# A change to a kernel

A Trainium2 kernel in raw Bass. Each change is traced through the code before it is run; then its result is given, and at the end why.

## The inputs

From the reference program:

~~~python
kernel_name = 'mk_perceiver_d1_seqx_r8_231b06'
~~~

The reference program's inputs, by name, type and shape:

~~~text
x: float32 [64, 64, 128]
ctx_1024: float32 [64, 128, 128]
mask_SxS2_bk1: bool [64, 128]
L0_xattn_Wq: float32 [128, 128]
L0_xattn_Wk: float32 [128, 128]
L0_xattn_Wv: float32 [128, 128]
L0_xattn_wq_h: float32 [128, 8]
L0_xattn_bq_h: float32 [8]
L0_xattn_wk_h: float32 [128, 8]
L0_xattn_bk_h: float32 [8]
L0_xattn_wv_h: float32 [128, 8]
L0_xattn_bv_h: float32 [8]
L0_xattn_Wo: float32 [128, 128]
L0_attn_Wq: float32 [128, 128]
L0_attn_bq: float32 [128]
L0_attn_Wk: float32 [2, 128, 128]
L0_attn_bk: float32 [2, 128]
L0_attn_Wv: float32 [2, 128, 128]
L0_attn_bv: float32 [2, 128]
L0_attn_Wo: float32 [128, 128]
L0_attn_bo: float32 [128]
L0_attn_ln_g: float32 [128]
L0_attn_ln_b: float32 [128]
L0_ffn_ln1_g: float32 [128]
L0_ffn_ln1_b: float32 [128]
L0_ffn_Wqkv: float32 [128, 384]
L0_ffn_Wproj: float32 [128, 128]
L0_ffn_ln2_g: float32 [128]
L0_ffn_ln2_b: float32 [128]
L0_ffn_Wgate: float32 [128, 8]
L0_ffn_W1: float32 [8, 128, 512]
L0_ffn_b1: float32 [8, 512]
L0_ffn_W2: float32 [8, 512, 128]
L0_ffn_b2: float32 [8, 128]
~~~

## The kernel

This version passes the check below. Parts that the changes do not touch are left out, as marked.

~~~python
from contextlib import ExitStack
import concourse.bass as bass
from concourse import mybir
ALU = mybir.AluOpType
ACT = mybir.ActivationFunctionType
F32 = mybir.dt.float32
BF16 = mybir.dt.bfloat16
U32 = mybir.dt.uint32
U8 = mybir.dt.uint8
X = mybir.AxisListType.X
P = 128
D = 128
B, S = 64, 64
KEYS = 128
H, HD = 16, 8
HH = H // 2
HH_DVE = 5
E, CAP = 8, 1024
FF = 512
FC = FF // P
U = 4
GROUPS = B * S // (U * P)
TB = 2
GB = U * TB
EPS = 1e-5
LN_STEPS = 2 * U + 1
SCALE = float(HD) ** -0.5
SLOTS = E * CAP
ZERO_STORES = 4
KV_BANK = (0, 1, 2, 0)
STATE_BANK = ((2, 0), (1, 0))
VW = HD + 1
C_IDENT = 0
C_COS = C_IDENT + P
C_SIN = C_COS + HD // 2
C_NSIN = C_SIN + HD // 2
C_BLOCK = C_NSIN + HD // 2
C_HEAD = C_BLOCK + D
C_RANK = C_HEAD + HH
C_EOFF = C_RANK + E
C_WIDTH = C_EOFF + E
L_IDENT = 0
L_TRI = L_IDENT + P
L_ONES = L_TRI + P
L_CAUSAL = L_ONES + P
L_WIDTH = L_CAUSAL + HH * S
def build_program(nc, t, out):
    xs = nc.dram_tensor("expert_in", [SLOTS, D], F32, kind="Internal").ap()
    ys = nc.dram_tensor("expert_out", [SLOTS, D], F32, kind="Internal").ap()
    x_groups = t["x"].rearrange("(g u w) s d -> g (w s) u d", u=U, w=TB)
    out_groups = out.rearrange("(g u w) s d -> g (w s) u d", u=U, w=TB)
    ctx_groups = t["ctx_1024"].rearrange("(g b) k d -> g k b d", b=GB)
    xs_rows = xs.rearrange("(e p r) d -> e p r d", e=E, p=P)
    ys_rows = ys.rearrange("(e p r) d -> e p r d", e=E, p=P)
    w1_rows = t["w1"]
    w2_rows = t["w2"].rearrange("e (c p) d -> e p c d", p=P)
    with ExitStack() as ctx:
        def sb(name, shape, dt=F32):
            return ctx.enter_context(nc.sbuf_tensor(name, shape, dt))
        names = """const_in weights_in zero_done prep prep_mm prep_cast presets prepared x_in ctx_in
            ln0 z0 z0T_mm ctxT_mm z0T ctxT q0_mm k0_mm v0_mm q0 k0 v0 s0_mm s0_step nmax0 p0 p0T_mm p0T o0_mm o0 y0_mm
            rsum0 x1 ln1 z1 z1T_mm z1T q1_mm q1 kv_mm kv state_mm state_half state o1_mm ln2 n1 n1T_mm n1T y1_mm x1c x2
            ln3 h h_T_mm hT qk_mm qk v_mm vx rope_a rope_b qkr qkT_mm qT kT kx kx_act
            s_mm smax ssub probs pT_mm pT pv_mm rsum attn attnT_mm attnT proj_mm z2 xp ln4 h2n h2g h2 h2T_mm h2T
            logit_mm route shift expd selected pos_mm slots scattered resid saved d_done
            w_in0 w_in1 rows_in0 rows_in1 tok_mm tok hid_mm hid exp_mm expert_out expert_stored
            root0 root1 root2 root3 root4 idx gathered0 gathered1 gather_free partial result result_stored""".split()
        s = {n: ctx.enter_context(nc.semaphore(n)) for n in names}
        cf = sb("const_f32", [P, C_WIDTH])
        cl = sb("const_bf16", [P, L_WIDTH], BF16)
        cl_f32 = sb("const_low_f32", [P, L_WIDTH])
        ident = cf[:, C_IDENT:C_IDENT + P]
# ... lines 73 to 76 left out
        head_mask = cf[:, C_HEAD:C_HEAD + HH]
        rank = cf[:, C_RANK:C_RANK + E]
        eoff = cf[:, C_EOFF:C_EOFF + E]
        ident_l = cl[:, L_IDENT:L_IDENT + P]
        tri_l = cl[:, L_TRI:L_TRI + P]
        ones_l = cl[:, L_ONES:L_ONES + P]
        causal_l = cl[:, L_CAUSAL:L_CAUSAL + HH * S]
# ... lines 84 to 108 left out
        g2 = sb("g2", [P, D])
        b2ln = sb("b2ln", [P, D])
        wgate = sb("wgate", [P, E])
        b1c = sb("b1c", [P, E * FC])
        b2 = sb("b2", [P, E, D])
        zeros = sb("zeros", [P, 2048])
        x_sb = sb("x_sb", [P, U, D])
        ctx_sb = sb("ctx_sb", [P, GB, D])
        ln_parts = sb("ln_parts", [P, 5, U, 6])
# ... lines 118 to 123 left out
        ctxT = sb("ctxT", [P, GB * KEYS])
# ... lines 125 to 128 left out
        smax0 = sb("smax0", [P, U])
        nmax0 = sb("nmax0", [P, U])
# ... lines 131 to 139 left out
        half_state = sb("half_state", [P, 2, TB, 2, D])
        state = sb("state", [P, 2, TB, 2, D])
        z2 = sb("z2", [P, U, D])
        h = sb("h", [P, U, D])
        hT = sb("hT", [P, U * P])
        qk = sb("qk", [P, U, 2 * D])
        rope_a = sb("rope_a", [P, U, 2 * D])
        rope_b = sb("rope_b", [P, U, 2 * D])
        qkr = sb("qkr", [P, U, 2 * D])
        vx = sb("vx", [P, GB, H // 2, 2, VW])
        qblk = sb("qblk", [P, U, 2, P])
# ... lines 151 to 153 left out
        probs = sb("probs", [P, 2, H * S])
        pT = sb("pT", [P, 2, H // 2, P])
        rsum = sb("rsum", [P, U, H])
        attn = sb("attn", [P, U, D])
        attnT = sb("attnT", [P, U * P])
        xp = sb("xp", [P, U, D])
        h2 = sb("h2", [P, U, D])
        h2T = sb("h2T", [P, U * P])
        lg = sb("lg", [P, 2, U, E])
        first = sb("first", [P, 2, U])
# ... lines 164 to 175 left out
        slot = sb("slot", [P, 6, 2, U])
        scatter_idx = sb("scatter_idx", [P, 2, U], U32)
        resid = sb("resid", [P, GROUPS, U, D])
        slots_all = sb("slots_all", [P, GROUPS, 2, U], U32)
        moments_all = sb("moments_all", [P, GROUPS, 2, U])
        gates_all = sb("gates_all", [P, GROUPS, 2, U])
        w1_sb = [sb(f"w1_sb{n}", [P, FF]) for n in range(2)]
        w2_sb = [sb(f"w2_sb{n}", [P, FC, D]) for n in range(2)]
        rows = [b[:, :, :].rearrange("p u (r d) -> p (u r) d", r=2) for b in (rope_a, rope_b)]
        tokT = sb("tokT", [P, 2, 512])
        hid = kx[:, :, :, :, :].rearrange("p (c v) h j k -> p c (v h) (j k)", c=2)
        y_sb = [kv[:, 2 * n:2 * n + 2, :].rearrange("p u (r d) -> p (u r) d", r=4) for n in range(2)]
        gather_idx = [sb(f"gather_idx{n}", [P, 2, U], U32) for n in range(2)]
        gathered = [b[:, :, :].rearrange("p (k v) (r d) -> p k (v r) d", k=2, r=2) for b in (qk, qkr)]
        bank = [ctx.enter_context(nc.psum_tensor(f"bank{n}", [P, 512], F32)) for n in range(8)]
        block = ctx.enter_context(nc.Block())
        def wait_apart(eng, sem, count):
            count = eng.compute_val(count)
            eng.wait_ge(s["weights_in"], 16 * len(LOADS))
            eng.wait_ge(sem, count)
        def wait_past(eng, sem, count):
            if not (isinstance(count, int) and count <= 0):
                eng.wait_ge(sem, count)
        def of_group(kept, g):
            return kept[:, bass.ds(g, 1), :, :].rearrange("p g a b -> p (g a) b")
        def pipeline(eng, iteration):
            iteration(0, None, None)
            iteration(1, 0, None)
            with eng.Fori(0, GROUPS - 2) as g:
                iteration(g + 2, g + 1, g)
            iteration(None, GROUPS - 1, GROUPS - 2)
            iteration(None, None, GROUPS - 1)
        def run(step, g, *more):
            if g is not None:
                step(g, *more)
        def over_tiles(ap, width):
            return ap.unsqueeze(1).broadcast_to([P, U, width])
        def per_tile(b):
            return b[:, :].rearrange("p (u n) -> p u n", u=U)
        LOADS = [(cf[:, :], t["const_f32"]), (cl_f32[:, :], t["const_low"]),
# ... lines 216 to 225 left out
        def _(sp):
            for dst, src in LOADS:
                sp.dma_start(dst, src).then_inc(s["weights_in"], 16)
            sp.dma_start(ctx_sb[:, :, :], ctx_groups[0]).then_inc(s["ctx_in"], 16)
            sp.dma_start(x_sb[:, :, :], x_groups[0]).then_inc(s["x_in"], 16)
            with sp.Fori(0, GROUPS - 1) as g:
                sp.wait_ge(s["ctxT_mm"], (g + 1) * 2)
                sp.dma_start(ctx_sb[:, :, :], ctx_groups[bass.ds(g + 1, 1)].rearrange("a k b d -> (a k) b d"))\
                    .then_inc(s["ctx_in"], 16)
                sp.wait_ge(s["x1"], (g + 1) * U)
                sp.dma_start(x_sb[:, :, :], x_groups[bass.ds(g + 1, 1)].rearrange("a k b d -> (a k) b d"))\
                    .then_inc(s["x_in"], 16)
            def load_expert(e, n, wait_rows=False):
                w_in, rows_in = (s["w_in0"], s["w_in1"])[n], (s["rows_in0"], s["rows_in1"])[n]
                sp.dma_start(w1_sb[n][:, :], w1_rows[bass.ds(e, 1)].rearrange("a p f -> (a p) f"))\
                    .then_inc(w_in, 16)
                sp.dma_start(w2_sb[n][:, :, :], w2_rows[bass.ds(e, 1)].rearrange("a p c d -> (a p) c d"))\
                    .then_inc(w_in, 16)
                sp.dma_start(rows[n], xs_rows[bass.ds(e, 1)].rearrange("a p r d -> (a p) r d"))\
                    .then_inc(rows_in, 16)
            def store_expert(e, n):
                sp.wait_ge(s["expert_out"], (e + 1) * 2)
                sp.dma_start(ys_rows[bass.ds(e, 1)].rearrange("a p r d -> (a p) r d"), y_sb[n])\
                    .then_inc(s["expert_stored"], 16)
                sp.wait_ge(s["expert_stored"], (e + 1) * 16)
            sp.wait_ge(s["scattered"], (GROUPS * U * 2 + ZERO_STORES) * 16)
            for n in range(2):
                load_expert(n, n)
            with sp.Fori(0, E // 2 - 1) as i:
                for n in range(2):
                    store_expert(i * 2 + n, n)
                    load_expert(i * 2 + (n + 2), n)
            for n in range(2):
                store_expert(E - 2 + n, n)
            with sp.Fori(0, GROUPS) as g:
                sp.wait_ge(s["result"], (g + 1) * U)
                sp.dma_start(out_groups[bass.ds(g, 1)].rearrange("a p u d -> (a p) u d"),
                             resid[:, bass.ds(g, 1), :, :].rearrange("p a u d -> p (a u) d"))\
                    .then_inc(s["result_stored"], 16)
            sp.wait_ge(s["result_stored"], GROUPS * 16)
        @block.gpsimd
        def _(pool):
            pool.memset(zeros[:, :], 0.0).then_inc(s["zero_done"], 1)
            pool.wait_ge(s["zero_done"], 1)
            for n in range(ZERO_STORES):
                pool.dma_start(xs.rearrange("(n p r) d -> n p (r d)", n=ZERO_STORES, p=P)[n], zeros[:, :])\
                    .then_inc(s["scattered"], 16)
            pool.memset(qblk[:, :, :, :], 0.0).then_inc(s["presets"], 1)
            pool.memset(vx[:, :, :, :, :], 0.0).then_inc(s["presets"], 1)
            pool.memset(count[:, :, :], 0.0).then_inc(s["presets"], 1)
            pool.memset(xp[:, :, :], 0.0).then_inc(s["resid"], 1)
            pool.memset(minus_half[:, :, :], -0.5).then_inc(s["presets"], 1)
            pool.wait_ge(s["presets"], 4)
            pool.memset(vx[0:S, :, :, 0, HD:VW], 1.0).then_inc(s["presets"], 1)
            pool.memset(vx[S:P, :, :, 1, HD:VW], 1.0).then_inc(s["presets"], 1)
            pool.wait_ge(s["weights_in"], 16 * len(LOADS))
            pool.wait_ge(s["prepared"], 1)
            pool.wait_ge(s["scattered"], ZERO_STORES * 16)
            def root(g, ln, steps, first, many, done):
                pool.wait_ge(ln, (g + 1) * steps)
                pool.tensor_tensor(rstd[:, first:first + many, :], var_eps[:, first:first + many, :],
                                   minus_half[:, 0:many, :], ALU.pow).then_inc(done, 1)
# ... lines 288 to 291 left out
            def b_rope(g):
                pool.wait_ge(s["qk"], (g + 1) * 2)
                halves = qk[:, :, :].rearrange("p u (c k f) -> p (u c) k f", k=2, f=4)
                crossed = rope_b[:, :, :].rearrange("p u (c k f) -> p (u c) k f", k=2, f=4)
                for k, table in ((0, nsin), (1, sin)):
                    pool.tensor_tensor(crossed[:, :, k, :], halves[:, :, 1 - k, :],
                                       table.unsqueeze(1).broadcast_to([P, U * 2 * H, 4]), ALU.mult)\
                        .then_inc(s["rope_b"], 1)
            def c_norm(g):
                pool.wait_ge(s["h2n"], (g + 1) * U)
                pool.tensor_tensor(h2[:, :, :], h2[:, :, :], over_tiles(g2[:, :], D), ALU.mult)\
                    .then_inc(s["h2g"], 1)
                pool.wait_ge(s["h2g"], g + 1)
                pool.tensor_tensor(h2[:, :, :], h2[:, :, :], over_tiles(b2ln[:, :], D), ALU.add)\
                    .then_inc(s["h2"], 1)
            def c_residual(g):
                pool.wait_ge(s["xp"], g + 1)
                pool.tensor_tensor(of_group(resid, g), of_group(resid, g), xp[:, :, :], ALU.add)\
                    .then_inc(s["resid"], 1)
            def c_scatter(g, k):
                if k == 0:
                    wait_apart(pool, s["slots"], g + 1)
                    pool.wait_ge(s["h2"], g + 1)
                for u in range(U):
                    pool.indirect_dma_start(
                        xs, bass.IndirectOffsetOnAxis(scatter_idx[:, k, u:u + 1], 0), h2[:, u, :], None,
                        bounds_check=SLOTS - 1, oob_is_err=False).then_inc(s["scattered"], 16)
            def iteration(a, b, c):
                run(root, a, s["ln0"], LN_STEPS, 0, 1, s["root0"])
                run(root, b, s["ln3"], LN_STEPS + 1, 3, 2, s["root3"])
                run(root, c, s["ln4"], LN_STEPS, 5, 1, s["root4"])
                run(b_rope, b)
                run(c_norm, c)
                run(c_residual, c)
                run(c_scatter, c, 0)
                run(root, a, s["ln1"], LN_STEPS, 1, 1, s["root1"])
                run(a_offset, a)
                run(c_scatter, c, 1)
                run(root, a, s["ln2"], LN_STEPS, 2, 1, s["root2"])
            pipeline(pool, iteration)
            pool.wait_ge(s["expert_stored"], E * 16)
            with pool.Fori(0, GROUPS // 2) as i:
                for n in range(2):
                    pool.wait_ge(s["gather_free"], i * 2 + (n + 1))
                    pool.tensor_copy(gather_idx[n][:, :, :],
                                     slots_all[:, bass.ds(i * 2 + n, 1), :, :].rearrange("p a k u -> p (a k) u"))\
                        .then_inc(s["idx"], 1)
                    wait_apart(pool, s["idx"], i * 2 + (n + 1))
                    for k in range(2):
                        for u in range(U):
                            pool.indirect_dma_start(
                                gathered[n][:, k, u, :], None, ys,
                                bass.IndirectOffsetOnAxis(gather_idx[n][:, k, u:u + 1], 0))\
                                .then_inc((s["gathered0"], s["gathered1"])[n], 16)
        @block.scalar
        def _(act):
            act.wait_ge(s["weights_in"], 16 * len(LOADS))
            act.wait_ge(s["prepared"], 1)
            act.wait_ge(s["presets"], 6)
            def a_context(g, n):
                act.wait_ge(s["ctxT_mm"], g * 2 + n + 1)
                act.activation(ctxT[:, n * 512:(n + 1) * 512], bank[n][:, :], ACT.Copy).then_inc(s["ctxT"], 1)
            def a_z0T(g):
                act.wait_ge(s["z0T_mm"], g + 1)
                act.activation(zT[:, :], bank[2][:, :], ACT.Copy).then_inc(s["z0T"], 1)
            def a_keys(g, n):
                act.wait_ge(s["k0_mm"], g * 2 + n + 1)
# ... lines 359 to 403 left out
            def b_exp(g, u):
                act.wait_ge(s["ssub"], g * U + u + 1)
                act.activation(probs[:, u % 2, :], probs[:, u % 2, :], ACT.Exp, scale=SCALE)\
                    .then_inc(s["probs"], 1)
            def b_probs_T(g, u, n):
                act.wait_ge(s["pT_mm"], (g * U + u) * 2 + n + 1)
                act.activation(pT[:, u % 2, 4 * n:4 * n + 4, :],
                               bank[5][:, :].rearrange("p (j t) -> p j t", j=4), ACT.Copy).then_inc(s["pT"], 1)
            def c_attnT(g):
                act.wait_ge(s["attnT_mm"], g + 1)
                act.activation(attnT[:, :], bank[7][:, :], ACT.Copy).then_inc(s["attnT"], 1)
            def c_h2T(g):
                act.wait_ge(s["h2T_mm"], g + 1)
                act.activation(h2T[:, :], bank[7][:, :], ACT.Copy).then_inc(s["h2T"], 1)
            def c_gates(g):
                act.wait_ge(s["expd"], g * 2 + 1)
                act.activation(expd[:, :, :], shifted[:, :, :], ACT.Exp).then_inc(s["expd"], 1)
            def iteration(a, b, c):
                run(a_context, a, 0)
                run(a_context, a, 1)
                run(c_attnT, c)
                run(a_z0T, a)
                run(b_hT, b)
                run(a_keys, a, 0)
                run(a_keys, a, 1)
                run(a_queries, a)
                run(c_h2T, c)
                run(b_qkT, b)
                run(b_keys, b, 0)
                run(b_keys, b, 1)
                run(a_softmax, a)
                run(a_p0T, a)
                run(c_gates, c)
                run(a_values, a)
                run(b_exp, b, 0)
                run(a_z1T, a)
                run(b_exp, b, 1)
                run(b_probs_T, b, 0, 0)
                run(b_probs_T, b, 0, 1)
                run(b_exp, b, 2)
                run(b_probs_T, b, 1, 0)
                run(a_q1, a)
                run(b_probs_T, b, 1, 1)
                run(b_exp, b, 3)
                run(b_probs_T, b, 2, 0)
                run(b_probs_T, b, 2, 1)
                run(b_probs_T, b, 3, 0)
                run(b_probs_T, b, 3, 1)
                run(a_n1T, a)
            pipeline(act, iteration)
            with act.Fori(0, E) as e:
                for c in range(2):
                    for f in range(FC):
                        wait_apart(act, s["hid_mm"], e * (2 * FC) + c * FC + f + 1)
                        act.activation(hid[:, c, f, :], bank[2 + f][:, :], ACT.Gelu,
                                       bias=b1c[:, bass.ds(e * FC + f, 1)]).then_inc(s["hid"], 1)
        @block.vector
        def _(dve):
            dve.wait_ge(s["weights_in"], 16 * len(LOADS))
            dve.tensor_reduce(wo_sum[:, :], wo_heads[:, :, :].rearrange("p h d -> p d h"), X, ALU.add)\
                .then_inc(s["prep"], 1)
            dve.tensor_copy(cl[:, :], cl_f32[:, :]).then_inc(s["prep_cast"], 1)
            dve.tensor_copy(fill[:, :], mask_u8[:, :]).then_inc(s["prep_cast"], 1)
            dve.wait_ge(s["prep_cast"], 2)
            dve.tensor_scalar(keep[:, :], fill[:, :], -1.0, 1.0, ALU.mult, ALU.add).then_inc(s["prep_cast"], 1)
            dve.wait_ge(s["prep_cast"], 3)
            dve.tensor_scalar(fill[:, :], fill[:, :], -1e9 / SCALE, None, ALU.mult).then_inc(s["prep"], 1)
            dve.tensor_tensor(wq1[:, :], wq1[:, :], ident, ALU.add).then_inc(s["prep"], 1)
            for k in range(4):
                dve.tensor_tensor(wkv[:, k * D:(k + 1) * D], wkv[:, k * D:(k + 1) * D], ident, ALU.add)\
                    .then_inc(s["prep_cast"], 1)
            dve.tensor_scalar(wo1_g[:, :], wo1[:, :], cols[:, 0:1], None, ALU.mult).then_inc(s["prep"], 1)
            dve.tensor_scalar(wqkv_g[:, :], wqkv[:, :], cols[:, 2:3], None, ALU.mult).then_inc(s["prep"], 1)
            for n in range(2):
                dve.tensor_scalar(bcols[:, n, :], ident, 0.0, cols[:, 2 * n + 1:2 * n + 2], ALU.mult, ALU.add)\
                    .then_inc(s["prep_cast"], 1)
            dve.wait_ge(s["prep_mm"], 1)
            dve.tensor_copy(xw[:, :, :], bank[0][:, 0:3 * HD].rearrange("p (c d) -> p c d", c=3))\
                .then_inc(s["prep"], 1)
            dve.tensor_copy(bqk[:, :], bank[1][:, 0:2 * D]).then_inc(s["prep"], 1)
            dve.tensor_copy(bv[0:S, :], bank[1][0:S, 2 * D:2 * D + D // 2]).then_inc(s["prep_cast"], 1)
            dve.tensor_copy(bv[S:P, :], bank[1][S:P, 2 * D + D // 2:3 * D]).then_inc(s["prep"], 1)
            dve.wait_ge(s["prep_cast"], 10)
            dve.tensor_tensor(c1[:, :], bank[2][:, 0:D], bo1[:, :], ALU.add).then_inc(s["prep"], 1)
            dve.wait_ge(s["prep"], 9)
            dve.memset(smax0[:, :], 0.0).then_inc(s["d_done"], 1)
            dve.memset(rsum0[:, :], 0.0).then_inc(s["prepared"], 1)
            dve.memset(nmax0[:, :], 0.0).then_inc(s["gather_free"], 2)
            dve.wait_ge(s["presets"], 6)
            def stats(g, n, sem, src, steps=LN_STEPS):
                at = 5 if n == 4 else n
                for u in range(U):
                    dve.bn_stats(ln_parts[:, n, u, :], src(u)).then_inc(sem, 1)
                wait_apart(dve, sem, g * steps + U)
                for u in range(U):
                    dve.bn_aggr(mv[:, n, u, :], ln_parts[:, n, u, :]).then_inc(sem, 1)
                dve.wait_ge(sem, g * steps + 2 * U)
                dve.tensor_scalar(var_eps[:, at, :], mv[:, n, :, 1], EPS, None, ALU.add).then_inc(sem, 1)
            def normalise(dst, n, k, src, sem):
                for u in range(U):
                    dve.tensor_scalar(dst[:, u, :], src(u), mv[:, n, u, 0:1], rstd[:, k, u:u + 1],
                                      ALU.subtract, ALU.mult).then_inc(sem, 1)
            def x2_tile(g, u):
                return resid[:, bass.ds(g, 1), u, :].rearrange("p a d -> p (a d)")
# ... lines 508 to 527 left out
                dve.tensor_scalar(nmax0[:, :], smax0[:, :], -SCALE, None, ALU.mult).then_inc(s["nmax0"], 1)
# ... lines 529 to 601 left out
                dve.tensor_tensor(qkr[:, :, :], rope_a[:, :, :], rope_b[:, :, :], ALU.add).then_inc(s["qkr"], 1)
# ... lines 603 to 644 left out
            def c_xp(g):
                dve.wait_ge(s["proj_mm"], g + 1)
                dve.wait_ge(s["resid"], g + 1)
                dve.wait_ge(s["z2"], (g + 1) * U)
                dve.tensor_tensor(xp[:, :, :], per_tile(bank[7]), z2[:, :, :], ALU.add).then_inc(s["xp"], 1)
                dve.wait_ge(s["xp"], g + 1)
                stats(g, 4, s["ln4"], lambda u: xp[:, u, :])
            def c_norm(g):
                dve.wait_ge(s["root4"], g + 1)
                dve.wait_ge(s["scattered"], g * (U * 2 * 16) + ZERO_STORES * 16)
                normalise(h2, 4, 5, lambda u: xp[:, u, :], s["h2n"])
            route_steps = 25
            step = [0]
            def link(g, ins):
                step[0] += 1
                ins.then_inc(s["route"], 1)
                dve.wait_ge(s["route"], g * route_steps + step[0])
            def over_experts(ap):
                return ap.unsqueeze(2).broadcast_to([P, U, E])
            def c_select(g):
# ... lines 665 to 682 left out
            def c_slots(g):
# ... lines 684 to 697 left out
                                          ALU.mult, ALU.add))
                link(g, dve.tensor_tensor(slot[:, 4, :, :], slot[:, 2, :, :], slot[:, 3, :, :], ALU.add))
                dve.tensor_copy(scatter_idx[:, :, :], slot[:, 4, :, :]).then_inc(s["slots"], 1)
                dve.tensor_copy(of_group(slots_all, g), slot[:, 2, :, :])
                dve.wait_ge(s["expd"], (g + 1) * 2)
                link(g, dve.tensor_reduce(esum[:, :], expd[:, :, 0:E], X, ALU.add))
                link(g, dve.reciprocal(gate[:, 0, :], esum[:, :]))
# ... lines 705 to 708 left out
            def iteration(a, b, c):
                run(b_stats, b)
                run(a_stats0, a)
                run(c_z2, c)
                run(b_norm, b)
                run(a_norm0, a)
                run(c_xp, c)
                run(b_qk, b, 0)
                run(b_qk, b, 1)
                run(b_rope, b)
                run(c_norm, c)
                run(b_values, b)
                run(b_rope_sum, b)
                run(a_v0, a)
                run(a_softmax, a)
                run(b_keys, b, 0)
                run(b_keys, b, 1)
                run(c_select, c)
                run(a_rsum0, a)
                run(c_slots, c)
                run(b_shift, b, 0)
                run(a_x1, a)
                run(a_norm1, a)
                run(b_shift, b, 1)
                run(a_kv, a, 0)
                run(b_shift, b, 2)
                run(a_kv, a, 1)
                run(b_attention, b, 0)
                run(a_kv, a, 2)
                run(a_kv, a, 3)
                run(b_attention, b, 1)
                run(b_shift, b, 3)
                run(a_state, a, 0)
                run(a_state, a, 1)
                run(b_attention, b, 2)
                run(a_stats2, a)
                run(b_attention, b, 3)
                run(a_norm2, a)
                run(a_x2, a)
            pipeline(dve, iteration)
            with dve.Fori(0, E // 2) as i:
                for n in range(2):
                    for c in range(2):
                        dve.wait_ge(s["tok_mm"], i * 4 + (2 * n + c + 1))
                        dve.tensor_copy(tokT[:, c, :], bank[c][:, :]).then_inc(s["tok"], 1)
                    for c in range(2):
                        dve.wait_ge(s["exp_mm"], i * 4 + (2 * n + c + 1))
                        dve.tensor_tensor(y_sb[n][:, 4 * c:4 * c + 4, :], per_tile(bank[6 + c]),
                                          b2[:, bass.ds(i * 2 + n, 1), :].broadcast_to([P, 4, D]), ALU.add)\
                            .then_inc(s["expert_out"], 1)
            with dve.Fori(0, GROUPS // 2) as i:
                for n in range(2):
                    dve.wait_ge((s["gathered0"], s["gathered1"])[n], (i + 1) * (U * 2 * 16))
                    for k in range(2):
                        for u in range(U):
                            acc = resid[:, bass.ds(i * 2 + n, 1), u, :].rearrange("p a d -> p (a d)")
                            if k == 1:
                                dve.wait_ge(s["partial"], i * (2 * U) + (n * U + u + 1))
                            ins = dve.scalar_tensor_tensor(
                                out=acc, in0=gathered[n][:, k, u, :],
                                scalar=gates_all[:, bass.ds(i * 2 + n, 1), k, u:u + 1].rearrange("p a u -> p (a u)"),
                                in1=acc, op0=ALU.mult, op1=ALU.add)
                            ins.then_inc(s["partial"] if k == 0 else s["result"], 1)
                    dve.wait_ge(s["result"], i * (2 * U) + (n + 1) * U)
                    dve.memset(smax0[:, :], 0.0).then_inc(s["gather_free"], 1)
        @block.tensor
        def _(pe):
            pe.wait_ge(s["weights_in"], 16 * len(LOADS))
            for k in range(3):
                pe.matmul(bank[0][:, k * HD:(k + 1) * HD], xw_T[:, k, :], xw_h[:, k, :], start=True, stop=True)
            pe.wait_ge(s["prep_cast"], 9)
            pe.matmul(bank[1][:, 0:3 * D], bcols[:, 1, :], wqkv[:, :], start=True, stop=True)
            pe.matmul(bank[2][:, 0:D], bcols[:, 0, :], wo1[:, :], start=True, stop=True).then_inc(s["prep_mm"], 1)
            pe.wait_ge(s["prepared"], 1)
            pe.wait_ge(s["presets"], 6)
            def transposes(dst, src, sem, ready, counts):
                for u in range(U):
# ... lines 786 to 794 left out
            def a_z0T(g):
                transposes(bank[2], z, s["z0T_mm"], s["z0"], g * U)
# ... lines 797 to 817 left out
            def a_p0T(g):
                transposes(bank[2], p0, s["p0T_mm"], s["p0"], g * U)
# ... lines 820 to 832 left out
            def a_z1T(g):
                transposes(bank[2], z, s["z1T_mm"], s["z1"], g * U)
# ... lines 835 to 868 left out
            def a_n1T(g):
                transposes(bank[1], z, s["n1T_mm"], s["n1"], g * U)
# ... lines 871 to 942 left out
            def c_h2T(g):
                pe.wait_ge(s["h2"], g + 1)
                for u in range(U):
                    mm = pe.transpose(bank[7][:, u * P:(u + 1) * P], h2[:, u, :], ident)
                mm.then_inc(s["h2T_mm"], 1)
# ... lines 948 to 964 left out
            def iteration(a, b, c):
                run(a_context, a, 0)
                run(a_context, a, 1)
                run(c_attnT, c)
                run(c_project, c)
                run(a_z0T, a)
                run(a_keys, a, 0)
                run(a_keys, a, 1)
                run(b_hT, b)
                run(b_qk, b, 0)
                run(b_qk, b, 1)
                run(b_values, b)
                run(a_queries, a)
                run(a_v0, a)
                run(c_h2T, c)
                run(c_logits, c)
                run(a_scores, a)
                run(b_qkT, b)
                run(a_p0T, a)
                run(a_values, a)
                run(c_count, c)
                run(b_scores, b, 0)
                run(a_y0, a)
                run(a_z1T, a)
                run(b_scores, b, 1)
                run(b_probs_T, b, 0, 0)
                run(a_kv, a, 0)
                run(b_probs_T, b, 0, 1)
                run(a_kv, a, 1)
                run(b_scores, b, 2)
                run(b_attend, b, 0)
                run(a_kv, a, 2)
                run(b_probs_T, b, 1, 0)
                run(a_kv, a, 3)
                run(b_probs_T, b, 1, 1)
                run(a_q1, a)
                run(b_scores, b, 3)
                run(b_attend, b, 1)
                run(a_states, a, 0)
                run(b_probs_T, b, 2, 0)
                run(b_probs_T, b, 2, 1)
                run(a_states, a, 1)
                run(b_attend, b, 2)
                run(b_probs_T, b, 3, 0)
                run(a_read_states, a)
                run(b_probs_T, b, 3, 1)
                run(b_attend, b, 3)
                run(a_n1T, a)
                run(a_y1, a)
            pipeline(pe, iteration)
            with pe.Fori(0, E // 2) as i:
                for n in range(2):
                    pe.wait_ge((s["w_in0"], s["w_in1"])[n], (i + 1) * 32)
                    pe.wait_ge((s["rows_in0"], s["rows_in1"])[n], (i + 1) * 16)
                    for c in range(2):
                        for r in range(4):
                            mm = pe.transpose(bank[c][:, r * P:(r + 1) * P], rows[n][:, 4 * c + r, :], ident)
                        mm.then_inc(s["tok_mm"], 1)
                    for c in range(2):
                        pe.wait_ge(s["tok"], i * 4 + (2 * n + c + 1))
# ... lines 1025 to 1036 left out
def constants():
# ... lines 1038 to 1047 left out
    f[:, C_HEAD:C_HEAD + HH] = (p[:, None] // HD) % HH == np.arange(HH)[None, :]
    f[:, C_RANK:C_RANK + E] = E - np.arange(E)
    f[:, C_EOFF:C_EOFF + E] = np.arange(E) * CAP - 1
    b = np.zeros((P, L_WIDTH), np.float32)
    b[:, L_IDENT:L_IDENT + P] = np.eye(P)
    b[:, L_TRI:L_TRI + P] = p[:, None] <= p[None, :]
    b[:, L_ONES:L_ONES + P] = 1.0
# ... lines 1055 to 1057 left out
def kernel(**inputs):
# ... lines 1059 to 1097 left out
    t = {
        n: nc.dram_tensor("in_" + n, list(v.shape), mybir.dt.from_np(v.dtype), kind="ExternalInput").ap()
        for n, v in arrays.items()}
    out = nc.dram_tensor("out", [B, S, D], F32, kind="ExternalOutput").ap()
# ... lines 1102 to 1105 left out
~~~

## The check

Each version is built for the chip and then run in the instruction-level simulator with its race detector on. The run must end, and the outputs must be finite and agree with the reference within bounds. A version can fail by a data race, a semaphore race, a deadlock, NaN or inf, wrong values, a read of memory that it has not written, or a refusal by the build. The simulator fills memory that was never written with NaN and refuses most reads of bytes that still belong to an earlier tile.

## Change 1, to the kernel above

~~~diff
--- before.py
+++ after.py
@@ -26,7 +26,10 @@
 LN_STEPS = 2 * U + 1
 SCALE = float(HD) ** -0.5
 SLOTS = E * CAP
+TOKENS = B * S
 ZERO_STORES = 4
+ROW = D + 1
+EMPTY = 65536.0
 KV_BANK = (0, 1, 2, 0)
 STATE_BANK = ((2, 0), (1, 0))
 VW = HD + 1
@@ -38,33 +41,36 @@
 C_HEAD = C_BLOCK + D
 C_RANK = C_HEAD + HH
 C_EOFF = C_RANK + E
-C_WIDTH = C_EOFF + E
+C_ROWID = C_EOFF + E
+C_WIDTH = C_ROWID + 2 * U
 L_IDENT = 0
 L_TRI = L_IDENT + P
 L_ONES = L_TRI + P
 L_CAUSAL = L_ONES + P
 L_WIDTH = L_CAUSAL + HH * S
 def build_program(nc, t, out):
-    xs = nc.dram_tensor("expert_in", [SLOTS, D], F32, kind="Internal").ap()
-    ys = nc.dram_tensor("expert_out", [SLOTS, D], F32, kind="Internal").ap()
+    xs = nc.dram_tensor("expert_in", [SLOTS, ROW], F32, kind="Internal").ap()
+    contributions = nc.dram_tensor("contributions", [2 * TOKENS, D], F32, kind="Internal").ap()
+    contributions_of = contributions.rearrange("(k g p u) d -> g p k u d", k=2, g=GROUPS, p=P)
     x_groups = t["x"].rearrange("(g u w) s d -> g (w s) u d", u=U, w=TB)
     out_groups = out.rearrange("(g u w) s d -> g (w s) u d", u=U, w=TB)
     ctx_groups = t["ctx_1024"].rearrange("(g b) k d -> g k b d", b=GB)
     xs_rows = xs.rearrange("(e p r) d -> e p r d", e=E, p=P)
-    ys_rows = ys.rearrange("(e p r) d -> e p r d", e=E, p=P)
     w1_rows = t["w1"]
     w2_rows = t["w2"].rearrange("e (c p) d -> e p c d", p=P)
     with ExitStack() as ctx:
         def sb(name, shape, dt=F32):
             return ctx.enter_context(nc.sbuf_tensor(name, shape, dt))
-        names = """const_in weights_in zero_done prep prep_mm prep_cast presets prepared x_in ctx_in
+        names = """const_in weights_in prep prep_mm prep_cast presets prepared x_in ctx_in
             ln0 z0 z0T_mm ctxT_mm z0T ctxT q0_mm k0_mm v0_mm q0 k0 v0 s0_mm s0_step nmax0 p0 p0T_mm p0T o0_mm o0 y0_mm
             rsum0 x1 ln1 z1 z1T_mm z1T q1_mm q1 kv_mm kv state_mm state_half state o1_mm ln2 n1 n1T_mm n1T y1_mm x1c x2
             ln3 h h_T_mm hT qk_mm qk v_mm vx rope_a rope_b qkr qkT_mm qT kT kx kx_act
             s_mm smax ssub probs pT_mm pT pv_mm rsum attn attnT_mm attnT proj_mm z2 xp ln4 h2n h2g h2 h2T_mm h2T
             logit_mm route shift expd selected pos_mm slots scattered resid saved d_done
             w_in0 w_in1 rows_in0 rows_in1 tok_mm tok hid_mm hid exp_mm expert_out expert_stored
-            root0 root1 root2 root3 root4 idx gathered0 gathered1 gather_free partial result result_stored""".split()
+            root0 root1 root2 root3 root4 blank_done row_id h2_twin y_idx
+            contributed0 contributed1 partial result result_stored""".split()
+        names += [f"joined{g}" for g in range(GROUPS)]
         s = {n: ctx.enter_context(nc.semaphore(n)) for n in names}
         cf = sb("const_f32", [P, C_WIDTH])
         cl = sb("const_bf16", [P, L_WIDTH], BF16)
@@ -77,6 +83,7 @@
         head_mask = cf[:, C_HEAD:C_HEAD + HH]
         rank = cf[:, C_RANK:C_RANK + E]
         eoff = cf[:, C_EOFF:C_EOFF + E]
+        row_id0 = cf[:, C_ROWID:C_ROWID + 2 * U].rearrange("p (k u) -> p k u", k=2)
         ident_l = cl[:, L_IDENT:L_IDENT + P]
         tri_l = cl[:, L_TRI:L_TRI + P]
         ones_l = cl[:, L_ONES:L_ONES + P]
@@ -111,7 +118,7 @@
         wgate = sb("wgate", [P, E])
         b1c = sb("b1c", [P, E * FC])
         b2 = sb("b2", [P, E, D])
-        zeros = sb("zeros", [P, 2048])
+        blank = sb("blank", [P, 8, ROW])
         x_sb = sb("x_sb", [P, U, D])
         ctx_sb = sb("ctx_sb", [P, GB, D])
         ln_parts = sb("ln_parts", [P, 5, U, 6])
@@ -143,8 +150,9 @@
         h = sb("h", [P, U, D])
         hT = sb("hT", [P, U * P])
         qk = sb("qk", [P, U, 2 * D])
-        rope_a = sb("rope_a", [P, U, 2 * D])
-        rope_b = sb("rope_b", [P, U, 2 * D])
+        rope_space = [sb(f"rope_space{n}", [P, 8, ROW]) for n in range(2)]
+        rope_a, rope_b = [b[:, :, :].rearrange("p r d -> p (r d)")[:, 0:U * 2 * D]
+                          .rearrange("p (u c) -> p u c", u=U) for b in rope_space]
         qkr = sb("qkr", [P, U, 2 * D])
         vx = sb("vx", [P, GB, H // 2, 2, VW])
         qblk = sb("qblk", [P, U, 2, P])
@@ -157,7 +165,9 @@
         attn = sb("attn", [P, U, D])
         attnT = sb("attnT", [P, U * P])
         xp = sb("xp", [P, U, D])
-        h2 = sb("h2", [P, U, D])
+        h2_rows = sb("h2_rows", [P, 2, U, ROW])
+        h2 = h2_rows[:, 0, :, 0:D]
+        row_id = h2_rows[:, :, :, D]
         h2T = sb("h2T", [P, U * P])
         lg = sb("lg", [P, 2, U, E])
         first = sb("first", [P, 2, U])
@@ -176,17 +186,20 @@
         slot = sb("slot", [P, 6, 2, U])
         scatter_idx = sb("scatter_idx", [P, 2, U], U32)
         resid = sb("resid", [P, GROUPS, U, D])
-        slots_all = sb("slots_all", [P, GROUPS, 2, U], U32)
         moments_all = sb("moments_all", [P, GROUPS, 2, U])
         gates_all = sb("gates_all", [P, GROUPS, 2, U])
         w1_sb = [sb(f"w1_sb{n}", [P, FF]) for n in range(2)]
         w2_sb = [sb(f"w2_sb{n}", [P, FC, D]) for n in range(2)]
-        rows = [b[:, :, :].rearrange("p u (r d) -> p (u r) d", r=2) for b in (rope_a, rope_b)]
+        rows = rope_space
         tokT = sb("tokT", [P, 2, 512])
         hid = kx[:, :, :, :, :].rearrange("p (c v) h j k -> p c (v h) (j k)", c=2)
         y_sb = [kv[:, 2 * n:2 * n + 2, :].rearrange("p u (r d) -> p (u r) d", r=4) for n in range(2)]
-        gather_idx = [sb(f"gather_idx{n}", [P, 2, U], U32) for n in range(2)]
-        gathered = [b[:, :, :].rearrange("p (k v) (r d) -> p k (v r) d", k=2, r=2) for b in (qk, qkr)]
+        y_idx = [sb(f"y_idx{n}", [P, 8], U32) for n in range(2)]
+        joined = [b[:, :, :].rearrange("p (k v) (r d) -> p k (v r) d", k=2, r=2) for b in (qk, qkr)]
+        joined += [b[:, :, :].rearrange("p (k u) d -> p k u d", k=2) for b in (ctx_sb,)]
+        joined += [ctxT[:, :].rearrange("p (k u d) -> p k u d", k=2, u=U)]
+        joined += [b[:, :, :, :, :].rearrange("p k b u d -> p k (b u) d") for b in (half_state, state)]
+        joined += [probs[:, n, :].rearrange("p (k u d) -> p k u d", k=2, u=U) for n in range(2)]
         bank = [ctx.enter_context(nc.psum_tensor(f"bank{n}", [P, 512], F32)) for n in range(8)]
         block = ctx.enter_context(nc.Block())
         def wait_apart(eng, sem, count):
@@ -235,41 +248,36 @@
                 sp.wait_ge(s["x1"], (g + 1) * U)
                 sp.dma_start(x_sb[:, :, :], x_groups[bass.ds(g + 1, 1)].rearrange("a k b d -> (a k) b d"))\
                     .then_inc(s["x_in"], 16)
-            def load_expert(e, n, wait_rows=False):
-                w_in, rows_in = (s["w_in0"], s["w_in1"])[n], (s["rows_in0"], s["rows_in1"])[n]
+            def load_rows(e, n):
+                sp.dma_start(rows[n][:, :, :], xs_rows[bass.ds(e, 1)].rearrange("a p r d -> (a p) r d"))\
+                    .then_inc((s["rows_in0"], s["rows_in1"])[n], 16)
+            def load_weights(e, n):
+                w_in = (s["w_in0"], s["w_in1"])[n]
                 sp.dma_start(w1_sb[n][:, :], w1_rows[bass.ds(e, 1)].rearrange("a p f -> (a p) f"))\
                     .then_inc(w_in, 16)
                 sp.dma_start(w2_sb[n][:, :, :], w2_rows[bass.ds(e, 1)].rearrange("a p c d -> (a p) c d"))\
                     .then_inc(w_in, 16)
-                sp.dma_start(rows[n], xs_rows[bass.ds(e, 1)].rearrange("a p r d -> (a p) r d"))\
-                    .then_inc(rows_in, 16)
-            def store_expert(e, n):
-                sp.wait_ge(s["expert_out"], (e + 1) * 2)
-                sp.dma_start(ys_rows[bass.ds(e, 1)].rearrange("a p r d -> (a p) r d"), y_sb[n])\
-                    .then_inc(s["expert_stored"], 16)
-                sp.wait_ge(s["expert_stored"], (e + 1) * 16)
+            for n in range(2):
+                load_weights(n, n)
             sp.wait_ge(s["scattered"], (GROUPS * U * 2 + ZERO_STORES) * 16)
             for n in range(2):
-                load_expert(n, n)
+                load_rows(n, n)
             with sp.Fori(0, E // 2 - 1) as i:
                 for n in range(2):
-                    store_expert(i * 2 + n, n)
-                    load_expert(i * 2 + (n + 2), n)
+                    sp.wait_ge(s["tok_mm"], i * 4 + (2 * n + 2))
+                    sp.wait_ge(s["y_idx"], i * 2 + (n + 1))
+                    load_rows(i * 2 + (n + 2), n)
+                    sp.wait_ge(s["exp_mm"], i * 4 + (2 * n + 2))
+                    load_weights(i * 2 + (n + 2), n)
             for n in range(2):
-                store_expert(E - 2 + n, n)
-            with sp.Fori(0, GROUPS) as g:
-                sp.wait_ge(s["result"], (g + 1) * U)
-                sp.dma_start(out_groups[bass.ds(g, 1)].rearrange("a p u d -> (a p) u d"),
-                             resid[:, bass.ds(g, 1), :, :].rearrange("p a u d -> p (a u) d"))\
-                    .then_inc(s["result_stored"], 16)
-            sp.wait_ge(s["result_stored"], GROUPS * 16)
+                sp.wait_ge(s[f"contributed{n}"], (GROUPS + SLOTS // P // 2) * 16)
+            for g in range(GROUPS):
+                sp.dma_start(joined[g], contributions_of[g]).then_inc(s[f"joined{g}"], 16)
         @block.gpsimd
         def _(pool):
-            pool.memset(zeros[:, :], 0.0).then_inc(s["zero_done"], 1)
-            pool.wait_ge(s["zero_done"], 1)
-            for n in range(ZERO_STORES):
-                pool.dma_start(xs.rearrange("(n p r) d -> n p (r d)", n=ZERO_STORES, p=P)[n], zeros[:, :])\
-                    .then_inc(s["scattered"], 16)
+            pool.memset(blank[:, :, :], 0.0).then_inc(s["blank_done"], 1)
+            pool.wait_ge(s["blank_done"], 1)
+            pool.memset(blank[:, :, D:ROW], EMPTY).then_inc(s["blank_done"], 1)
             pool.memset(qblk[:, :, :, :], 0.0).then_inc(s["presets"], 1)
             pool.memset(vx[:, :, :, :, :], 0.0).then_inc(s["presets"], 1)
             pool.memset(count[:, :, :], 0.0).then_inc(s["presets"], 1)
@@ -279,6 +287,11 @@
             pool.memset(vx[0:S, :, :, 0, HD:VW], 1.0).then_inc(s["presets"], 1)
             pool.memset(vx[S:P, :, :, 1, HD:VW], 1.0).then_inc(s["presets"], 1)
             pool.wait_ge(s["weights_in"], 16 * len(LOADS))
+            pool.wait_ge(s["blank_done"], 2)
+            for n in range(ZERO_STORES):
+                pool.dma_start(xs.rearrange("(n p a r) d -> n p a r d", n=ZERO_STORES, p=P, r=8)[n],
+                               blank[:, :, :].unsqueeze(1).broadcast_to([P, SLOTS // (ZERO_STORES * P * 8), 8, ROW]))\
+                    .then_inc(s["scattered"], 16)
             pool.wait_ge(s["prepared"], 1)
             pool.wait_ge(s["scattered"], ZERO_STORES * 16)
             def root(g, ln, steps, first, many, done):
@@ -299,11 +312,13 @@
                         .then_inc(s["rope_b"], 1)
             def c_norm(g):
                 pool.wait_ge(s["h2n"], (g + 1) * U)
-                pool.tensor_tensor(h2[:, :, :], h2[:, :, :], over_tiles(g2[:, :], D), ALU.mult)\
-                    .then_inc(s["h2g"], 1)
+                pool.tensor_tensor(h2, h2, over_tiles(g2[:, :], D), ALU.mult).then_inc(s["h2g"], 1)
                 pool.wait_ge(s["h2g"], g + 1)
-                pool.tensor_tensor(h2[:, :, :], h2[:, :, :], over_tiles(b2ln[:, :], D), ALU.add)\
-                    .then_inc(s["h2"], 1)
+                pool.tensor_tensor(h2, h2, over_tiles(b2ln[:, :], D), ALU.add).then_inc(s["h2"], 1)
+            def c_blank(g):
+                for k in range(2):
+                    pool.dma_start(contributions_of[bass.ds(g, 1)].rearrange("a p k u d -> (a p) k u d")[:, k],
+                                   blank[:, 0:U, 0:D]).then_inc(s[f"contributed{k}"], 16)
             def c_residual(g):
                 pool.wait_ge(s["xp"], g + 1)
                 pool.tensor_tensor(of_group(resid, g), of_group(resid, g), xp[:, :, :], ALU.add)\
@@ -312,9 +327,12 @@
                 if k == 0:
                     wait_apart(pool, s["slots"], g + 1)
                     pool.wait_ge(s["h2"], g + 1)
+                    pool.wait_ge(s["row_id"], g + 2)
+                else:
+                    wait_apart(pool, s["h2_twin"], g + 1)
                 for u in range(U):
                     pool.indirect_dma_start(
-                        xs, bass.IndirectOffsetOnAxis(scatter_idx[:, k, u:u + 1], 0), h2[:, u, :], None,
+                        xs, bass.IndirectOffsetOnAxis(scatter_idx[:, k, u:u + 1], 0), h2_rows[:, k, u, :], None,
                         bounds_check=SLOTS - 1, oob_is_err=False).then_inc(s["scattered"], 16)
             def iteration(a, b, c):
                 run(root, a, s["ln0"], LN_STEPS, 0, 1, s["root0"])
@@ -322,6 +340,7 @@
                 run(root, c, s["ln4"], LN_STEPS, 5, 1, s["root4"])
                 run(b_rope, b)
                 run(c_norm, c)
+                run(c_blank, c)
                 run(c_residual, c)
                 run(c_scatter, c, 0)
                 run(root, a, s["ln1"], LN_STEPS, 1, 1, s["root1"])
@@ -329,20 +348,18 @@
                 run(c_scatter, c, 1)
                 run(root, a, s["ln2"], LN_STEPS, 2, 1, s["root2"])
             pipeline(pool, iteration)
-            pool.wait_ge(s["expert_stored"], E * 16)
-            with pool.Fori(0, GROUPS // 2) as i:
+            for n in range(2):
+                pool.wait_ge(s[f"contributed{n}"], GROUPS * 16)
+            with pool.Fori(0, E // 2) as i:
                 for n in range(2):
-                    pool.wait_ge(s["gather_free"], i * 2 + (n + 1))
-                    pool.tensor_copy(gather_idx[n][:, :, :],
-                                     slots_all[:, bass.ds(i * 2 + n, 1), :, :].rearrange("p a k u -> p (a k) u"))\
-                        .then_inc(s["idx"], 1)
-                    wait_apart(pool, s["idx"], i * 2 + (n + 1))
-                    for k in range(2):
-                        for u in range(U):
+                    wait_apart(pool, s["y_idx"], i * 2 + (n + 1))
+                    for c in range(2):
+                        wait_apart(pool, s["expert_out"], i * 4 + (2 * n + c + 1))
+                        for r in range(4 * c, 4 * c + 4):
                             pool.indirect_dma_start(
-                                gathered[n][:, k, u, :], None, ys,
-                                bass.IndirectOffsetOnAxis(gather_idx[n][:, k, u:u + 1], 0))\
-                                .then_inc((s["gathered0"], s["gathered1"])[n], 16)
+                                contributions, bass.IndirectOffsetOnAxis(y_idx[n][:, r:r + 1], 0), y_sb[n][:, r, :],
+                                None, bounds_check=2 * TOKENS - 1, oob_is_err=False)\
+                                .then_inc(s[f"contributed{n}"], 16)
         @block.scalar
         def _(act):
             act.wait_ge(s["weights_in"], 16 * len(LOADS))
@@ -415,6 +432,9 @@
             def c_h2T(g):
                 act.wait_ge(s["h2T_mm"], g + 1)
                 act.activation(h2T[:, :], bank[7][:, :], ACT.Copy).then_inc(s["h2T"], 1)
+            def c_twin(g):
+                act.wait_ge(s["h2"], g + 1)
+                act.activation(h2_rows[:, 1, :, 0:D], h2, ACT.Copy).then_inc(s["h2_twin"], 1)
             def c_gates(g):
                 act.wait_ge(s["expd"], g * 2 + 1)
                 act.activation(expd[:, :, :], shifted[:, :, :], ACT.Exp).then_inc(s["expd"], 1)
@@ -428,6 +448,7 @@
                 run(a_keys, a, 1)
                 run(a_queries, a)
                 run(c_h2T, c)
+                run(c_twin, c)
                 run(b_qkT, b)
                 run(b_keys, b, 0)
                 run(b_keys, b, 1)
@@ -457,6 +478,12 @@
                         wait_apart(act, s["hid_mm"], e * (2 * FC) + c * FC + f + 1)
                         act.activation(hid[:, c, f, :], bank[2 + f][:, :], ACT.Gelu,
                                        bias=b1c[:, bass.ds(e * FC + f, 1)]).then_inc(s["hid"], 1)
+            with act.Fori(0, GROUPS) as g:
+                act.wait_ge(s["result"], (g + 1) * U)
+                act.dma_start(out_groups[bass.ds(g, 1)].rearrange("a p u d -> (a p) u d"),
+                              resid[:, bass.ds(g, 1), :, :].rearrange("p a u d -> p (a u) d"))\
+                    .then_inc(s["result_stored"], 16)
+            act.wait_ge(s["result_stored"], GROUPS * 16)
         @block.vector
         def _(dve):
             dve.wait_ge(s["weights_in"], 16 * len(LOADS))
@@ -488,7 +515,7 @@
             dve.wait_ge(s["prep"], 9)
             dve.memset(smax0[:, :], 0.0).then_inc(s["d_done"], 1)
             dve.memset(rsum0[:, :], 0.0).then_inc(s["prepared"], 1)
-            dve.memset(nmax0[:, :], 0.0).then_inc(s["gather_free"], 2)
+            dve.tensor_copy(row_id, row_id0).then_inc(s["row_id"], 1)
             dve.wait_ge(s["presets"], 6)
             def stats(g, n, sem, src, steps=LN_STEPS):
                 at = 5 if n == 4 else n
@@ -653,6 +680,8 @@
                 dve.wait_ge(s["root4"], g + 1)
                 dve.wait_ge(s["scattered"], g * (U * 2 * 16) + ZERO_STORES * 16)
                 normalise(h2, 4, 5, lambda u: xp[:, u, :], s["h2n"])
+                dve.wait_ge(s["row_id"], g + 1)
+                dve.tensor_scalar(row_id, row_id, float(P * U), None, ALU.add).then_inc(s["row_id"], 1)
             route_steps = 25
             step = [0]
             def link(g, ins):
@@ -698,7 +727,6 @@
                                           ALU.mult, ALU.add))
                 link(g, dve.tensor_tensor(slot[:, 4, :, :], slot[:, 2, :, :], slot[:, 3, :, :], ALU.add))
                 dve.tensor_copy(scatter_idx[:, :, :], slot[:, 4, :, :]).then_inc(s["slots"], 1)
-                dve.tensor_copy(of_group(slots_all, g), slot[:, 2, :, :])
                 dve.wait_ge(s["expd"], (g + 1) * 2)
                 link(g, dve.tensor_reduce(esum[:, :], expd[:, :, 0:E], X, ALU.add))
                 link(g, dve.reciprocal(gate[:, 0, :], esum[:, :]))
@@ -748,6 +776,9 @@
             pipeline(dve, iteration)
             with dve.Fori(0, E // 2) as i:
                 for n in range(2):
+                    wait_apart(dve, s[f"contributed{n}"], (i + 1) * (8 * 16))
+                    dve.wait_ge((s["rows_in0"], s["rows_in1"])[n], (i + 1) * 16)
+                    dve.tensor_copy(y_idx[n][:, :], rows[n][:, :, D]).then_inc(s["y_idx"], 1)
                     for c in range(2):
                         dve.wait_ge(s["tok_mm"], i * 4 + (2 * n + c + 1))
                         dve.tensor_copy(tokT[:, c, :], bank[c][:, :]).then_inc(s["tok"], 1)
@@ -756,21 +787,17 @@
                         dve.tensor_tensor(y_sb[n][:, 4 * c:4 * c + 4, :], per_tile(bank[6 + c]),
                                           b2[:, bass.ds(i * 2 + n, 1), :].broadcast_to([P, 4, D]), ALU.add)\
                             .then_inc(s["expert_out"], 1)
-            with dve.Fori(0, GROUPS // 2) as i:
-                for n in range(2):
-                    dve.wait_ge((s["gathered0"], s["gathered1"])[n], (i + 1) * (U * 2 * 16))
-                    for k in range(2):
-                        for u in range(U):
-                            acc = resid[:, bass.ds(i * 2 + n, 1), u, :].rearrange("p a d -> p (a d)")
-                            if k == 1:
-                                dve.wait_ge(s["partial"], i * (2 * U) + (n * U + u + 1))
-                            ins = dve.scalar_tensor_tensor(
-                                out=acc, in0=gathered[n][:, k, u, :],
-                                scalar=gates_all[:, bass.ds(i * 2 + n, 1), k, u:u + 1].rearrange("p a u -> p (a u)"),
-                                in1=acc, op0=ALU.mult, op1=ALU.add)
-                            ins.then_inc(s["partial"] if k == 0 else s["result"], 1)
-                    dve.wait_ge(s["result"], i * (2 * U) + (n + 1) * U)
-                    dve.memset(smax0[:, :], 0.0).then_inc(s["gather_free"], 1)
+            dve.wait_ge(s["resid"], GROUPS + 1)
+            for g in range(GROUPS):
+                dve.wait_ge(s[f"joined{g}"], 16)
+                for k in range(2):
+                    for u in range(U):
+                        if k == 1:
+                            dve.wait_ge(s["partial"], g * U + u + 1)
+                        dve.scalar_tensor_tensor(
+                            out=resid[:, g, u, :], in0=joined[g][:, k, u, :], scalar=gates_all[:, g, k, u:u + 1],
+                            in1=resid[:, g, u, :], op0=ALU.mult, op1=ALU.add)\
+                            .then_inc(s["partial"] if k == 0 else s["result"], 1)
         @block.tensor
         def _(pe):
             pe.wait_ge(s["weights_in"], 16 * len(LOADS))
@@ -1018,7 +1045,7 @@
                     pe.wait_ge((s["rows_in0"], s["rows_in1"])[n], (i + 1) * 16)
                     for c in range(2):
                         for r in range(4):
-                            mm = pe.transpose(bank[c][:, r * P:(r + 1) * P], rows[n][:, 4 * c + r, :], ident)
+                            mm = pe.transpose(bank[c][:, r * P:(r + 1) * P], rows[n][:, 4 * c + r, 0:D], ident)
                         mm.then_inc(s["tok_mm"], 1)
                     for c in range(2):
                         pe.wait_ge(s["tok"], i * 4 + (2 * n + c + 1))
@@ -1048,6 +1075,8 @@
     f[:, C_HEAD:C_HEAD + HH] = (p[:, None] // HD) % HH == np.arange(HH)[None, :]
     f[:, C_RANK:C_RANK + E] = E - np.arange(E)
     f[:, C_EOFF:C_EOFF + E] = np.arange(E) * CAP - 1
+    place = np.arange(2)[None, :, None] * TOKENS + p[:, None, None] * U + np.arange(U)[None, None, :] - P * U
+    f[:, C_ROWID:C_ROWID + 2 * U] = place.reshape(P, 2 * U)
     b = np.zeros((P, L_WIDTH), np.float32)
     b[:, L_IDENT:L_IDENT + P] = np.eye(P)
     b[:, L_TRI:L_TRI + P] = p[:, None] <= p[None, :]
~~~

### Trace

1. Hunks in order.
- Constants: `TOKENS` = 4096, `ROW` = 129, `EMPTY` = 65536.0; `C_ROWID` adds 8 columns to `cf`.
- DRAM: `xs` becomes [8192, 129]; `ys` is replaced by `contributions` [8192, 128], viewed "(k g p u)".
- Semaphores: out go `zero_done`, `idx`, `gathered0/1`, `gather_free`; in come `blank_done`, `row_id`, `h2_twin`, `y_idx`, `contributed0/1`, `joined0..7`.
- SBUF: `blank` [P,8,129]; `rope_space` holds `rope_a/b` and `rows`; `h2_rows` [P,2,4,129] holds `h2`, its twin and `row_id`; `y_idx`; eight `joined` aliases; `slots_all` removed.
- SP: weights and rows load separately, with new waits; `joined` loads; stores removed.
- Pool: blank fill of `xs`, `c_blank`, scatter of 129-wide rows, scatter of `y_sb` into `contributions`.
- ACT: `c_twin`; the output store moves here.
- DVE: `row_id` set and advanced; `y_idx` copy behind a `contributed` wait; unrolled combine.
- PE: transpose reads `0:D`. Host: `place`.

2. Sizes. GROUPS = 4096 / 512 = 8. `rows[n]` [P,8,129] matches `xs_rows[e]`, r = 8192/(8·128) = 8. The fill has a = 8192/(4·128·8) = 2, and the broadcast source is [P,2,8,129]. Each `joined` entry is [P,2,4,128]: 2 + 1 + 1 + 2 + 2 = 8 entries. Semaphores grow by about nine, against the 256 on the core, of which some are reserved. SBUF use falls, since `zeros` (8192 B) becomes `blank` (4128 B) and `h2` grows by only about 2 KiB.

3. Row ids. `place` = k·4096 + p·4 + u − 512. The first copy brings `row_id` to 1; `c_norm(g)` waits for g+1, adds 512 and brings it to g+2. For g = 0 the id is k·4096 + 4p + u; for g = 7 it is 3584 more, at most 8191. That is the row of "(k g p u)". Could the add overwrite ids that a scatter still reads? `dve.wait_ge(s["scattered"], g * 128 + 64)` precedes it, and no scatter of group g can be issued before `h2n`, so the count is the full total of earlier groups. Pool reads ids after `pool.wait_ge(s["row_id"], g + 2)`. The values are exact in fp32.

4. Twin. `c_twin(g)` waits `h2` ≥ g+1, which follows `h2n` of g, which follows the `scattered` wait; the old twin has therefore been read out. Can `normalise` of g+1 overwrite `h2` during the copy? It waits for the k = 1 scatters of g, issued after `h2_twin` ≥ g+1. No cycle arises: `c_twin` sits after `c_h2T`, whose transposes already needed `h2` ≥ g+1.

5. Fill and blanks. `blank_done` ≥ 2 precedes the fill and every `c_blank`. Empty slots carry 65536 > 8191 and are dropped by `bounds_check`. `c_blank(g)` adds 16 to each `contributed{k}`, so after group 7 each stands at 128 = GROUPS·16, which Pool waits for before its scatter loop. The blanks land before any scatter to `contributions`.

6. Counts on `contributed{n}`. Each expert issues 8 scatters, 128 in all. Buffer n serves experts n, n+2, n+4, n+6. Totals: 128 after the blanks, 256 after trip 0, 384, 512, and 640 after trip 3. SP waits for (8 + 32)·16 = 640, the full total. DVE waits `(i + 1) * 128`: 128 at i = 0 (blanks), 256 at i = 1 (expert n scattered), 512 at i = 3.

7. Can a DVE wait on `contributed{n}` be met by the wrong increments? At i = 0, 128 can come only from blanks, because Pool's first scatter waits for `y_idx` ≥ n+1, raised after DVE's wait. At i = 1, trip 1's scatters need `y_idx` ≥ 2+n+1, again behind the wait for 256. The Trainium skill, DMA: Bandwidth & Descriptors, warns that a partial count on a shared semaphore can be filled by a later DMA; here each waited value equals everything issued so far. The same wait protects `y_idx[n]` and `y_sb[n]` against overwrite while scatters read them, which replaces the removed `expert_stored` wait.

8. Reload of `rows[n]`. Readers are PE's 8 transposes and DVE's id copy. For i = 0, n = 0 SP waits `tok_mm` ≥ 2 and `y_idx` ≥ 1; for i = 2, n = 1 it waits 12 and 6, then loads expert 7. The increment sits on the last transpose, and the Trainium skill, TensorE: Matmul & The Clock Gate, states that matmuls complete in program order. `rows_in{n}` has one DMA in flight at a time. The first loads into `rope_space` wait on `scattered` ≥ 1088, after group 7's scatters, which lie one pipeline stage past the last rope and depend on it through attention.

9. Reload of weights. `exp_mm` ≥ 4i + 2n + 2 counts both halves of expert 2i+n, as DVE's waits `i*4 + 2n + c + 1` confirm. The expert matmuls are left out (lines 1025 to 1036). The first loads now come before the `scattered` wait, but `w1_sb` and `w2_sb` alias nothing. PE waits `w_in` ≥ (i+1)·32 with only that pair in flight. SP's order is acyclic: rows 2 (after expert 0's transposes), weights 2 (after `exp_mm` 2), rows 3 (after `tok_mm` 4), all reachable from loads already issued.

10. Neighbours on DVE. `y_idx` copy is followed by `tokT` copies and `y_sb` writes, all separate buffers. Pool scatters half c after `expert_out` ≥ 4i + 2n + c + 1. At i = 1, n = 0 DVE waits for expert 0's scatters, which need `expert_out` 1 and 2, both raised earlier. The F32 to U32 copy of a strided column has the form of the `scatter_idx` copy and holds integers below 2^24. Each token and k owns one slot, so scatter targets are unique.

11. `joined` aliases. SP writes `qk`, `qkr`, `ctx_sb`, `ctxT`, `half_state`, `state`, `probs` after both counts reach 640. Their readers belong to stages a and b, partly left out; their results feed group 7's `h2`, the scatters, the expert loads and so the 640. The expert phase uses `kx`, `kv`, `tokT`, none of them in `joined`. Each load has its own semaphore.

12. Combine. `resid` ≥ 9 is the preset plus 8 `c_residual`. `partial` ≥ 4g + u + 1 orders k = 1 after k = 0. ACT stores group g after `result` ≥ 4(g+1), after its Gelu loop, and waits for 128 at the end.

13. Removed lines. With `memset(nmax0)` gone, is `nmax0` read unwritten? `dve.tensor_scalar(nmax0[:, :], smax0[:, :], -SCALE, ...)` writes it whole. With `slots_all` gone, a dropped token now gets a blank zero row, provided slot 4 sends it out of bounds; those lines of `c_slots` are left out. Row 4c+r of the transposes returns as `y_sb[n][:, 4c+r]`, paired with `y_idx[n][:, r]` of the same index.

14. Weighing. No printed wait is short or unreachable. The riskiest new access is DVE's rewrite of `y_idx[n]` and `y_sb[n]` while Pool's scatters read them, closed by `wait_apart(dve, s[f"contributed{n}"], (i + 1) * (8 * 16))`. Residual risk lies in the build accepting the broadcast fill and the register-indexed `c_blank` DMA, and in the left-out lines. The version is expected to pass.

Verdict before the run: it passes the check (chance of passing: 70 in 100).

### Result

The version passed the check.

## Why change 1 passed

A near version failed with a data race:

~~~text
RaceCondition: Single-core race (core 0)
READ(resid) without proper synchronization with prior op WRITE(resid) which is Pool instruction #178, but this READ is only synchronized with Pool instructions through #175.
Prior Instruction I-356 :  PL TensorTensor wait:S[xp]>=8 out=[dt.float32@resid_set+3584:[[4096, 128], [1, 512]]] in=[dt.float32@resid_set+3584:[[4096, 128], [1, 512]], dt.float32@xp_set:[[512, 128], [1, 512]]] op=AluOpType.add  update:S[resid]++1
[cut]
~~~

From that version to this one:

~~~diff
--- before.py
+++ after.py
@@ -788,4 +788,5 @@
                                           b2[:, bass.ds(i * 2 + n, 1), :].broadcast_to([P, 4, D]), ALU.add)\
                             .then_inc(s["expert_out"], 1)
+            dve.wait_ge(s["resid"], GROUPS + 1)
             for g in range(GROUPS):
                 dve.wait_ge(s[f"joined{g}"], 16)
~~~

The easiest place to break is the combine's access to `resid`. Pool's last `c_residual` adds `xp` into group 7, and DVE later reads it as `in1=resid[:, g, u, :]`. The near version's message names the writer: a Pool TensorTensor with `wait:S[xp]>=8` at offset 3584 = 7·512, which is `c_residual(7)`. The reader is cut off and is likely the combine.

The rule comes from the message: a read must be synchronized with the writer's engine at least through the writing instruction, #178, and it was covered only through #175, likely the `h2` add of `c_norm(7)`. After `c_residual(7)` Pool issues only DMAs, so the chain `scattered`, `contributed`, `joined{g}` carries no completion of it.

The added line `dve.wait_ge(s["resid"], GROUPS + 1)` closes this. Its count of 9 is one increment from `pool.memset(xp...)` plus eight from `c_residual`, so it waits on the writer's own increment.

The original kernel ran the same `c_residual` without such a wait. There the order likely came from Pool's later `tensor_copy(gather_idx...)`, whose `idx` increment gated the gathers that DVE waited for. This change removes that copy. Behaviour on the chip: not run.

The trace in hindsight. Step 12 decided it by counting `resid` ≥ 9 as the preset plus 8 `c_residual`, but it did not ask what that wait replaced. Step 13 missed that the removed `idx` wait likely carried that order, and step 14 ranked the rewrite of `y_idx[n]` and `y_sb[n]` as riskiest instead; the counts 128, 256, 512 and 640 of step 6 hold. Steps 8, 9, 10, 11 and 13 rested partly on left-out lines: attention, the expert matmuls, `c_slots`, stages a and b. The pass settles that the build accepts the broadcast fill and the register-indexed `c_blank` DMA, and that the simulator sees no race on the `joined` aliases.

To carry over. When a change removes a compute instruction whose increment sat on the path to a later reader, list the earlier writes of that engine that only this increment covered. If the engine issues only DMAs after such a write, look for a wait on the write's own semaphore at its full count.
